# A change to a kernel

A Trainium2 kernel in Tile for eight cores. Each change is traced through the code before it is run; then its result is given, and at the end why.

## The inputs

From the reference program:

~~~python
kernel_name = 'mk_decoder_preln_d1_seqx_r4_0f9587'
~~~

The reference program's inputs, by name, type and shape, before any split over the cores:

~~~text
x: bfloat16 [4, 512, 512]
ctx_512: bfloat16 [4, 512, 128]
L0_attn_wq_w: bfloat16 [512, 512]
L0_attn_wq_b: bfloat16 [512]
L0_attn_wk_w: bfloat16 [512, 128]
L0_attn_wk_b: bfloat16 [128]
L0_attn_wv_w: bfloat16 [512, 128]
L0_attn_wv_b: bfloat16 [128]
L0_attn_o_w: bfloat16 [512, 512]
L0_attn_o_b: bfloat16 [512]
L0_xattn_W: bfloat16 [1, 256]
L0_xattn_b: bfloat16 [1]
L0_ffn_gate_w: bfloat16 [8, 512]
L0_ffn_w1: bfloat16 [8, 512, 704]
L0_ffn_w2: bfloat16 [8, 352, 512]
L0_ffn_sw1: bfloat16 [352, 512]
L0_ffn_sw2: bfloat16 [352, 512]
L0_ffn_sw3: bfloat16 [512, 352]
~~~

## The kernel

This version passes the check below.

~~~python
import numpy as np
from concourse import bass, mybir
from concourse.libnrt import PhysicalAddress, get_dma_mask_from_physical, logical_to_physical_core_id
BF = mybir.dt.bfloat16
F32 = mybir.dt.float32
AF = mybir.ActivationFunctionType
OP = mybir.AluOpType
ET = mybir.EngineType
NP_BF = mybir.dt.np(BF)
D = 512
T = 512
I = 352
E = 8
CH = ((0, 128), (128, 128), (256, 96))
EPS = 1e-5
def input_shard_spec():
    return {
        "x": (("core_a", "core_b"), None, None),
        "ctx_512": (("core_a", "core_b"), None, None),
    }
def _tables():
    half = 16
    inv = 1.0 / 10000.0 ** (np.arange(half, dtype=np.float32) / half)
    ang = np.arange(T, dtype=np.float32)[:, None] * inv[None, :]
    cos = np.tile(np.cos(ang), (1, 2)).astype(np.float32)
    sin = np.tile(np.sin(ang), (1, 2)).astype(np.float32)
    sin = sin * np.where(np.arange(32) < 16, -1.0, 1.0).astype(np.float32)[None, :]
    cs = np.concatenate([cos, sin], axis=1)
    kt = cs.reshape(4, 128, 64).transpose(1, 0, 2).reshape(128, 256)
    ident = np.eye(128, dtype=np.float32)
    per_half = []
    for h in range(2):
        own = cs.reshape(4, 2, 64, 64)[:, h]
        qt = own.reshape(2, 2, 64, 64).transpose(1, 2, 0, 3).reshape(128, 128)
        mask = np.where(np.arange(128)[:, None] <= (h * 64 + np.arange(64))[None, :], 0.0, -30000.0).astype(np.float32)
        per_half.append(np.concatenate([ident, kt, qt, mask], axis=1))
    return np.stack(per_half).astype(NP_BF)
class Clock:
    def __init__(self):
        self.free = {"pe": 1.9, "act": 1.6, "dve": 1.3, "pool": 0.6, "dma": 0.0, "sp": 0.3}
        self.w = {}
        self.r = {}
        self.rd = {}
        self.psum = set()
        self.held = set()
        self.prev = {}
        self.tags = {}
        self.cols = {}
    def key(self, ap):
        return ap.tensor.name
    def alloc(self, pool_name, bufs, tag, ap):
        lst = self.tags.setdefault((pool_name, tag), [])
        k = self.key(ap)
        if pool_name.startswith("ps"):
            self.psum.add(k)
        if len(lst) >= bufs:
            self.prev[k] = lst[-bufs]
        lst.append(k)
    def slot_free(self, pool_name, bufs, tag):
        lst = self.tags.get((pool_name, tag), [])
        if len(lst) >= bufs and lst[-bufs] in self.held:
            return 1.0e6
        return self.touched(lst[-bufs]) + 0.15 if len(lst) >= bufs else 0.0
    def hold(self, ap):
        self.held.add(self.key(ap))
    def drop(self, ap):
        self.held.discard(self.key(ap))
    def touched(self, k):
        return max(self.w.get(k, (0.0, ""))[0], self.r.get(k, 0.0))
    def avail(self, ap, eng="pe"):
        t, e = self.w.get(self.key(ap), (0.0, eng))
        if e == eng:
            return t + (0.12 if eng == "dve" else 0.0)
        return t + 0.19
    def op(self, eng, dur, reads, writes, cols=0.0):
        st = self.free[eng]
        for ap in reads:
            st = max(st, self.avail(ap, eng))
            k = self.key(ap)
            if k in self.psum and self.rd.get(k, eng) != eng:
                st = max(st, self.r.get(k, 0.0) + 0.15)
        for ap in writes:
            k = self.key(ap)
            st = max(st, self.r.get(k, 0.0))
            if k in self.prev:
                st = max(st, self.touched(self.prev.pop(k)) + 0.15)
        if eng == "pe":
            tick = int((st + 8.6) / 3.4133)
            if self.cols.get(tick - 1, 0) < 3060:
                dur *= 1.62
            self.cols[tick] = self.cols.get(tick, 0) + cols
        end = st + dur
        self.free[eng] = end
        for ap in reads:
            k = self.key(ap)
            self.r[k] = max(self.r.get(k, 0.0), end)
            self.rd[k] = eng
        for ap in writes:
            self.w[self.key(ap)] = (max(end, self.w.get(self.key(ap), (0.0, ""))[0]), eng)
        return end
def _n(ap):
    n = 1
    for d in ap.shape[1:]:
        n *= d
    return n
class Eng:
    def __init__(self, clock, name, real):
        self._c, self._name, self._real = clock, name, real
    def __getattr__(self, fn):
        real = getattr(self._real, fn)
        c, eng = self._c, self._name
        def call(*args, **kw):
            aps = {}
            if args:
                aps["out"] = args[0]
                for i, a_ in enumerate(args[1:]):
                    if hasattr(a_, "tensor"):
                        aps[i] = a_
            aps.update({k: v for k, v in kw.items() if hasattr(v, "tensor")})
            out = aps.pop("out")
            n = _n(out)
            writes = [out] + ([aps.pop("accum_out")] if "accum_out" in aps else [])
            reads = list(aps.values())
            wide = any(str(v.dtype).endswith("float32") for v in reads + [out] if _n(v) > 8)
            cols = 0.0
            if eng == "pe":
                dur = n / 1950.0
                cols = n * reads[-1].shape[0] / 128.0
                if n in (132, 256) and len(out.shape) == 3:
                    dur *= 1.8
            elif eng == "act":
                dur = 0.055 + n * 0.83e-3
            elif fn == "bn_stats":
                dur = 0.6
            elif eng == "dve":
                dur = 0.07 + n * (1.03e-3 if wide else 0.5e-3)
            elif fn == "memset":
                dur = 0.05 + n * 0.8e-3
            elif fn == "tensor_scalar":
                dur = 0.06 + n * 1.0e-3
            else:
                dur = 0.06 + n * 2.2e-3 if n > 4 else 0.5
            c.op(eng, dur, reads, writes, cols)
            return real(*args, **kw)
        return call
class Pool_:
    def __init__(self, clock, name, bufs, real):
        self.c, self.name, self.bufs, self.real = clock, name, bufs, real
    def tile(self, shape, dt, name, tag=None):
        kw = {} if tag is None else {"tag": tag}
        ap = self.real.tile(shape, dt, name=name, **kw)
        self.c.alloc(self.name, self.bufs, tag or name, ap)
        return ap
class Order:
    def __init__(self, clock, filler):
        self.c = clock
        self.streams = []
        self.filler = filler
        self.now = 0.0
    def add(self, gen):
        s = [gen, []]
        self.streams.append(s)
        self.step(s)
        return s
    def step(self, s):
        try:
            s[1] = next(s[0]) or []
        except StopIteration:
            self.streams.remove(s)
    def ready(self, s):
        t = 0.0
        gate = 0.0
        for x in s[1]:
            if isinstance(x, str):
                if x != "np":
                    gate = self.c.free[x] - 0.1
            elif callable(x):
                t = max(t, x())
            elif isinstance(x, tuple):
                t = max(t, x[0].c.slot_free(x[0].name, x[0].bufs, x[1]))
            else:
                t = max(t, self.c.avail(x))
        return max(t, min(gate, t + 0.6))
    def run(self, until=None):
        while self.streams:
            if until is not None and until():
                return
            now = self.now = max(self.now, self.c.free["pe"])
            r = [(self.ready(s), s) for s in self.streams]
            go = [s for t, s in r if t <= now + 0.04]
            pick = next((s for s in go if any(isinstance(x, str) for x in s[1])), go[0] if go else None)
            if pick is None:
                t, pick = min(r, key=lambda v: v[0])
                if self.filler is not None and t - now > 0.3:
                    self.filler(t - 0.15)
                self.now = max(now, t)
            self.step(pick)
def kernel(tc, ins, outs):
    nc = tc.nc
    with tc.manual_schedule(engines={ET.PE, ET.Activation, ET.DVE, ET.Pool}):
        _body(tc, nc, ins, outs[0])
def _body(tc, nc, ins, out):
    x, ctx = ins["x"], ins["ctx_512"]
    half_d = nc.inline_tensor(_tables(), name="half_tab")
    half_sp = nc.sync.partition_id() % 2
    half_dv = nc.vector.partition_id() % 2
    ck = Clock()
    pe, act, dve, gp = (Eng(ck, n, r) for n, r in (("pe", nc.tensor), ("act", nc.scalar), ("dve", nc.vector), ("pool", nc.gpsimd)))
    with (
        tc.sbuf_pool(name="sb", bufs=1) as sb,
        tc.sbuf_pool(name="wk", bufs=2) as wk_,
        tc.sbuf_pool(name="wa", bufs=8) as wa_,
        tc.psum_pool(name="psS", bufs=2) as psS_,
        tc.psum_pool(name="psM", bufs=2) as psM_,
        tc.psum_pool(name="psG", bufs=2) as psG_,
        tc.psum_pool(name="psY", bufs=1) as psY_,
    ):
        wk, wa = Pool_(ck, "wk", 2, wk_), Pool_(ck, "wa", 8, wa_)
        psS, psM, psG = Pool_(ck, "psS", 2, psS_), Pool_(ck, "psM", 2, psM_), Pool_(ck, "psG", 2, psG_)
        psY = Pool_(ck, "psY", 1, psY_)
        Y0_, Y1_ = (psY, "yp0"), (psY, "yp1")
        S_, M_, G_ = (psS, "S"), (psM, "misc"), (psG, "gu")
        def bank(name, slot=M_, dt=F32, shape=None):
            return slot[0].tile(shape or [128, 512], dt, name=name, tag=slot[1])
        def row(ap):
            return ap.rearrange("(o f) -> o f", o=1)
        def ld(q, out, in_, slow=1.0):
            eng = {"sp": nc.sync, "act": nc.scalar, "pool": nc.gpsimd}[q]
            eng.dma_start(out=out, in_=in_)
            cost = 0.5 if q == "pool" else 0.36
            qq = "pool" if q == "pool" else "sp"
            ck.free[qq] += cost
            size = 1
            for d in out.shape:
                size *= d
            st = max(ck.free["dma"], ck.free[qq] + 1.0)
            ck.free["dma"] = st + size * 2 / 330e3 * slow
            k = ck.key(out)
            ck.w[k] = (max(ck.w.get(k, (0.0, ""))[0], ck.free["dma"] + 0.9), "dma")
        xs = [sb.tile([128, D], BF, name=f"xs{j}", tag=f"xs{j}") for j in range(4)]
        ld("sp", xs[0][:], x[0, 0:128, :])
        ld("act", xs[1][:], x[0, 128:256, :])
        htab = sb.tile([128, 128 + 256 + 128 + 64], BF, name="htab")
        ld("sp", htab[:], half_d[bass.ds(half_sp, 1), :, :].rearrange("o p f -> (o p) f"))
        ident = htab[:, 0:128]
        ktab = htab[:, 128:384].rearrange("p (j s d) -> p j s d", j=4, s=2)
        qtab = htab[:, 384:512].rearrange("p (t s d) -> p t s d", t=2, s=2)
        mask = htab[:, 512:576]
        wkv = sb.tile([128, 4, 256], BF, name="wkv")
        ld("act", wkv[:, :, 0:128], ins["L0_attn_wk_w"].rearrange("(k p) f -> p k f", p=128), 2.0)
        ld("sp", wkv[:, :, 128:256], ins["L0_attn_wv_w"].rearrange("(k p) f -> p k f", p=128), 2.0)
        brow = sb.tile([1, 768], BF, name="brow")
        orow = sb.tile([1, 512], BF, name="orow")
        wx = sb.tile([128, 2], BF, name="wx")
        xb = sb.tile([128, 1], BF, name="xb")
        ld("pool", brow[:, 512:640], row(ins["L0_attn_wk_b"]))
        ld("pool", brow[:, 640:768], row(ins["L0_attn_wv_b"]))
        ld("pool", brow[:, 0:512], row(ins["L0_attn_wq_b"]))
        ld("pool", orow[:], row(ins["L0_attn_o_b"]))
        ld("pool", wx[:], ins["L0_xattn_W"].rearrange("o (c p) -> p (o c)", p=128))
        ld("pool", xb[:], row(ins["L0_xattn_b"]).broadcast_to([128, 1]))
        wq_s = sb.tile([128, 4, D], BF, name="wq_s")
        ld("act", wq_s[:], ins["L0_attn_wq_w"].rearrange("(k p) f -> p k f", p=128))
        for j in range(2, 4):
            ld("sp", xs[j][:], x[0, j * 128:(j + 1) * 128, :])
        ctxs = sb.tile([128, 4, 128], BF, name="ctxs")
        ld("sp", ctxs[:], ctx[0].rearrange("(j p) d -> p j d", p=128), 2.0)
        xo = sb.tile([128, 2, D], BF, name="xo")
        xr = x.rearrange("o (j hh r) f -> (o j) hh r f", hh=2, r=64)
        for t in range(2):
            for jj in range(2):
                ld("sp", xo[jj * 64:(jj + 1) * 64, t, :], xr[2 * t + jj, bass.ds(half_sp, 1), :, :].rearrange("o r f -> (o r) f"))
        gate = sb.tile([8, D], BF, name="gate")
        ld("sp", gate[:], ins["L0_ffn_gate_w"][:, :])
        wo_s = sb.tile([128, 4, D], BF, name="wo_s")
        ld("sp", wo_s[:], ins["L0_attn_o_w"].rearrange("(k p) f -> p k f", p=128))
        sw_raw = [sb.tile([128, 3, D], BF, name=f"sw_raw{w}") for w in range(2)]
        for w, nm in enumerate(("L0_ffn_sw1", "L0_ffn_sw2")):
            ld("sp", sw_raw[w][:, 0:2, :], ins[nm][0:256, :].rearrange("(k p) f -> p k f", p=128))
            ld("sp", sw_raw[w][0:96, 2, :], ins[nm][256:352, :])
        sw3_raw = sb.tile([128, 4, I], BF, name="sw3_raw")
        ld("sp", sw3_raw[:], ins["L0_ffn_sw3"].rearrange("(k p) f -> p k f", p=128))
        w1 = []
        w2 = []
        for e in range(E):
            w1.append(sb.tile([128, 4, 2 * I], BF, name=f"w1_{e}"))
            w2.append(sb.tile([128, 3, D], BF, name=f"w2_{e}"))
            ld("sp", w1[e][:], ins["L0_ffn_w1"][e].rearrange("(k p) f -> p k f", p=128))
            ld("sp", w2[e][:, 0:2, :], ins["L0_ffn_w2"][e, 0:256, :].rearrange("(k p) f -> p k f", p=128))
            ld("sp", w2[e][0:96, 2, :], ins["L0_ffn_w2"][e, 256:352, :])
        warm = sb.tile([128, 256], BF, name="warm")
        nc.vector.memset(warm[:], 0.25)
        ones = sb.tile([1, 128], BF, name="ones")
        nc.vector.memset(ones[:], 1.0)
        mhalf = sb.tile([128, 2], F32, name="mhalf")
        nc.vector.memset(mhalf[:], -0.5)
        vaug = [sb.tile([128, 2, 4, 33], BF, name=f"vaug{t}") for t in range(2)]
        actw = sb.tile([128, 1], F32, name="actw")
        nc.scalar.activation(out=actw[:], in_=mhalf[:, 0:1], func=AF.Exp)
        cwb = [sb.tile([128, E + 1, 128], BF, name=f"cwb{t}") for t in range(2)]
        krz = sb.tile([128, 2, 640], BF, name="krz")
        P = [[sb.tile([128, 2 * t + 2, 4, 128], BF, name=f"P{t}{b}") for b in range(2)] for t in range(2)]
        every = [sb.tile([128, 8, D], BF, name=f"every{t}") for t in range(2)]
        sink = psY.tile([128, D], F32, name="sink", tag="yp1")
        for t in range(2):
            nc.vector.memset(vaug[t][:], 1.0)
        for t in range(2):
            for b in range(2):
                nc.vector.memset(P[t][b][:, 2 * t + 1, :, 0:64], 0.0)
        nc.gpsimd.memset(krz[:].rearrange("p a b -> p (a b)").bitcast(F32), 0.0)
        ck.free["pool"] = 4.3
        for t in range(2):
            nc.vector.memset(cwb[t][:, 0, :], 0.5)
        ck.free["dve"] = 3.3
        ck.free["act"] = 3.1
        def dummies(until):
            while ck.free["pe"] < until and ck.cols.get(int((ck.free["pe"] + 8.6) / 3.4133), 0) < 3200:
                pe.matmul(sink[:, 0:256], warm[:, 0:128], warm[:, 0:256], start=True, stop=True)
        def evac(out, in_):
            n = _n(out)
            ta = max(ck.free["act"], ck.avail(in_, "act")) + n * 0.83e-3
            td = max(ck.free["dve"], ck.avail(in_, "dve")) + n * 0.55e-3
            if ta < td:
                act.copy(out=out, in_=in_)
            else:
                dve.tensor_copy(out=out, in_=in_)
        DV_, AC_, NP_ = "dve", "act", "np"
        def later(d):
            at = max(order.now, ck.free["pe"]) + d
            return lambda: at
        def rstd_of(var_ap, dst, n):
            ve = wk.tile([128, n], F32, name="ve")
            dve.tensor_scalar(out=ve[:], in0=var_ap, scalar1=EPS, scalar2=None, op0=OP.add)
            gp.tensor_tensor(out=dst, in0=ve[:], in1=mhalf[:, 0:n], op=OP.pow)
        xnT = [sb.tile([128, 4, 128], BF, name=f"xnT{j}") for j in range(4)]
        xown = [sb.tile([128, 4, 128], BF, name=f"xown{t}") for t in range(2)]
        kT = [sb.tile([128, 2, 4, 128], BF, name=f"kT{t}") for t in range(2)]
        qT = [sb.tile([128, 4, 128], BF, name=f"qT{t}") for t in range(2)]
        def stage_qkv(t):
            Q_ = (M_, G_)[t]
            st = sb.tile([128, 2, 6], F32, name=f"st{t}")
            mv = sb.tile([128, 2, 2], F32, name=f"mv{t}")
            xns = []
            if t == 0:
                rs = []
                for jj in range(2):
                    yield [xs[jj], DV_]
                    dve.bn_stats(out=st[:, jj, :], in_=xs[jj][:])
                    dve.bn_aggr(out=mv[:, jj, :], in_=st[:, jj, :])
                    rs.append(wk.tile([128, 1], F32, name=f"rs{jj}"))
                    rstd_of(mv[:, jj, 1:2], rs[jj][:], 1)
                for jj in range(2):
                    yield [rs[jj], DV_]
                    xn = sb.tile([128, D], BF, name=f"xn{jj}")
                    dve.tensor_scalar(out=xn[:], in0=xs[jj][:], scalar1=mv[:, jj, 0:1], scalar2=rs[jj][:],
                                      op0=OP.subtract, op1=OP.mult)
                    xns.append(xn)
            else:
                sm, nm, ss, ve, rr = (sb.tile([128, 2], F32, name=f"ln1_{q}") for q in range(5))
                for jj in range(2):
                    yield [xs[2 + jj], AC_]
                    xn = sb.tile([128, D], BF, name=f"xn{2 + jj}")
                    act.activation(out=xn[:], in_=xs[2 + jj][:], func=AF.Identity, accum_out=sm[:, jj:jj + 1])
                    xns.append(xn)
                yield [sm, NP_]
                gp.tensor_scalar(out=nm[:], in0=sm[:], scalar1=-1.0 / D, scalar2=None, op0=OP.mult)
                for jj in range(2):
                    yield [nm, AC_]
                    act.activation(out=xns[jj][:], in_=xs[2 + jj][:], func=AF.Square, bias=nm[:, jj:jj + 1], accum_out=ss[:, jj:jj + 1])
                yield [ss, NP_]
                gp.tensor_scalar(out=ve[:], in0=ss[:], scalar1=1.0 / D, scalar2=EPS, op0=OP.mult, op1=OP.add)
                gp.tensor_tensor(out=rr[:], in0=ve[:], in1=mhalf[:], op=OP.pow)
                for jj in range(2):
                    yield [rr, NP_]
                    gp.tensor_scalar(out=xns[jj][:], in0=xs[2 + jj][:], scalar1=nm[:, jj:jj + 1], scalar2=rr[:, jj:jj + 1], op0=OP.add, op1=OP.mult)
            for jj in range(2):
                yield [xns[jj], htab, Q_]
                tp = bank("tp", Q_, BF, [128, 4, 128])
                for k in range(4):
                    pe.transpose(tp[:, k, :], xns[jj][:, k * 128:(k + 1) * 128], ident)
                evac(xnT[2 * t + jj][:], tp[:])
                yield [xnT[2 * t + jj], DV_]
                dve.tensor_copy(out=xown[t][:, :, jj * 64:(jj + 1) * 64],
                                in_=xnT[2 * t + jj][:].rearrange("p k (h r) -> p k h r", h=2)[:, :, bass.ds(half_dv, 1), :].rearrange("p k h r -> p k (h r)"))
            yield [wkv, brow, Q_]
            kvp = bank("kvp", Q_)
            ck.hold(kvp)
            for jj in range(2):
                yield [xnT[2 * t + jj]]
                for k in range(4):
                    pe.matmul(kvp[:, jj * 256:(jj + 1) * 256], xnT[2 * t + jj][:, k, :], wkv[:, k, :], start=(k == 0), stop=False)
                pe.matmul(kvp[:, jj * 256:(jj + 1) * 256], ones[:], brow[:, 512:768], start=False, stop=True)
            qc = wk.tile([128, 16, 32], BF, name="qc")
            qs = wk.tile([128, 16, 32], BF, name="qs")
            qr = wk.tile([128, 4, 4, 32], BF, name="qr")
            kc = wk.tile([128, 2, 4, 32], BF, name="kc")
            ks = wk.tile([128, 2, 4, 32], BF, name="ks")
            kr = krz
            kr_d = kr[:].rearrange("p j (g r) -> p j g r", g=4)[:, :, :, 0:32]
            def q_proj():
                yield [xown[t], wq_s, Q_]
                qp = bank("qp", Q_)
                ck.hold(qp)
                for k in range(4):
                    if k == 2:
                        yield []
                    pe.matmul(qp[:], xown[t][:, k, :], wq_s[:, k, :], start=(k == 0), stop=False)
                pe.matmul(qp[:], ones[:], brow[:, 0:512], start=False, stop=True)
                return qp
            kt_ = ktab[:, 2 * t:2 * t + 2]
            ke = (dve, gp)[t]
            kvin = kvp
            if t == 1:
                kvin = sb.tile([128, D], BF, name="kv_sb", tag="xs1")
                yield [kvp, AC_]
                act.copy(out=kvin[:], in_=kvp[:])
                ck.drop(kvp)
            kv4 = kvin[:].rearrange("p (j s f) -> p j s f", j=2, s=2)
            kin = kv4[:, :, 0, :].rearrange("p j (g d) -> p j g d", g=4)
            if t == 0:
                qp = yield from q_proj()
            yield [kvin, (DV_, NP_)[t]]
            ke.tensor_tensor(out=kc[:], in0=kin, in1=kt_[:, :, 0:1, :].broadcast_to([128, 2, 4, 32]), op=OP.mult)
            for s_ in range(2):
                ke.tensor_tensor(out=ks[:, :, :, s_ * 16:(s_ + 1) * 16], in0=kin[:, :, :, (1 - s_) * 16:(2 - s_) * 16],
                                 in1=kt_[:, :, 1:2, s_ * 16:(s_ + 1) * 16].broadcast_to([128, 2, 4, 16]), op=OP.mult)
            ke.tensor_tensor(out=kr_d, in0=kc[:], in1=ks[:], op=OP.add)
            va = dict(out=vaug[t][:, :, :, 0:32], in_=kv4[:, :, 1, :].rearrange("p j (g d) -> p j g d", g=4))
            if t == 0:
                act.copy(**va)
                ck.drop(kvp)
            else:
                gp.tensor_copy(**va)
                qp = yield from q_proj()
            qin = qp
            if t == 1:
                qin = sb.tile([128, D], BF, name="q_sb", tag="xs0")
                yield [qp, AC_]
                act.copy(out=qin[:], in_=qp[:])
                ck.drop(qp)
            src = qin[:].rearrange("p (h d) -> p h d", h=16)
            yield [qin, DV_]
            dve.tensor_tensor(out=qc[:], in0=src, in1=qtab[:, t, 0:1, :].broadcast_to([128, 16, 32]), op=OP.mult)
            yield [kr, Q_]
            tk = bank("tk", Q_, BF, [128, 2, 4, 128])
            for jj in range(2):
                for g in range(4):
                    pe.transpose(tk[:, jj, g, :], kr[:, jj, g * 128:(g + 1) * 128], ident)
            act.copy(out=kT[t][:], in_=tk[:])
            for s_ in range(2):
                yield [DV_]
                dve.tensor_tensor(out=qs[:, :, s_ * 16:(s_ + 1) * 16], in0=src[:, :, (1 - s_) * 16:(2 - s_) * 16],
                                  in1=qtab[:, t, 1:2, s_ * 16:(s_ + 1) * 16].broadcast_to([128, 16, 16]), op=OP.mult)
            ck.drop(qp)
            yield [DV_]
            dve.tensor_tensor(out=qr[:].rearrange("p c g d -> p g c d"), in0=qc[:].rearrange("p (g c) d -> p g c d", g=4),
                              in1=qs[:].rearrange("p (g c) d -> p g c d", g=4), op=OP.add)
            yield [qr, Q_]
            tq = bank("tq", Q_, BF, [128, 4, 128])
            for c in range(4):
                pe.transpose(tq[:, c, :], qr[:, c].rearrange("p g d -> p (g d)"), ident)
            evac(qT[t][:], tq[:])
        scale = 1.0 / float(np.sqrt(np.float32(32)))
        attn = [sb.tile([128, D], BF, name=f"attn{t}") for t in range(2)]
        def stage_attn(t):
            nkb = 2 * t + 2
            mb = mask[:, None, :].broadcast_to([128, 4, 64])
            def pv_of(g):
                Pg = P[t][g % 2]
                pv = bank("pv")
                for c in range(4):
                    for kb in range(nkb):
                        pe.matmul(pv[:, c * 33:(c + 1) * 33], Pg[:, kb, c, :], vaug[kb // 2][:, kb % 2, g, :],
                                  start=(kb == 0), stop=(kb == nkb - 1))
                pv3 = pv[:, 0:132].rearrange("p (c d) -> p c d", c=4)
                rc = wk.tile([128, 4, 1], F32, name="rc")
                dve.reciprocal(out=rc[:], in_=pv3[:, :, 32:33])
                dve.tensor_tensor(out=attn[t][:, g * 128:(g + 1) * 128].rearrange("p (c d) -> p c d", c=4),
                                  in0=pv3[:, :, 0:32], in1=rc[:].broadcast_to([128, 4, 32]), op=OP.mult)
            for g in range(4):
                Pg = P[t][g % 2]
                for kb in range(nkb):
                    yield [kT[kb // 2], qT[t], S_]
                    S = psS.tile([128, 4, 128], F32, name="S", tag="S")
                    diag = kb - 2 * t
                    lo_q = 64 if diag == 1 else 0
                    pe.matmul(S[:, :, lo_q:128], kT[kb // 2][:, kb % 2, g, :], qT[t][:, :, lo_q:128], start=True, stop=(diag < 0))
                    if diag >= 0:
                        pe.matmul(S[:, :, diag * 64:diag * 64 + 64], ident, mb, start=False, stop=True)
                    act.activation(out=Pg[:, kb, :, lo_q:128], in_=S[:, :, lo_q:128], func=AF.Exp, scale=scale)
                    if kb == 1 and g > 0:
                        yield [P[t][(g - 1) % 2], M_]
                        pv_of(g - 1)
            state[f"attn{t}"] = True
            yield [P[t][1], M_]
            pv_of(3)
        t2 = [sb.tile([128, D], BF, name=f"t2_{t}") for t in range(2)]
        ctxT = sb.tile([128, 4, 2, 64], BF, name="ctxT")
        gateT = sb.tile([128, 4, 8], BF, name="gateT")
        def stage_sig():
            yield [ctxs, G_]
            tp = bank("tpc", G_, BF, [128, 4, 128])
            for j in range(4):
                pe.transpose(tp[:, j, :], ctxs[:, j, :], ident)
            act.copy(out=ctxT[:].rearrange("p j h r -> p j (h r)"), in_=tp[:])
            cto = sb.tile([128, 4, 64], BF, name="cto")
            dve.tensor_copy(out=cto[:], in_=ctxT[:, :, bass.ds(half_dv, 1), :].rearrange("p j h r -> p j (h r)"))
            yield [gate, G_]
            tg = bank("tg", G_, BF, [128, 4, 8])
            for k in range(4):
                pe.transpose(tg[:, k, :], gate[:, k * 128:(k + 1) * 128], ident[0:8, 0:8])
            act.copy(out=gateT[:], in_=tg[:])
            yield [cto, G_, wx, xb]
            si = bank("si", G_)
            for t in range(2):
                pe.matmul(si[:, t:t + 1], cto[:, 2 * t:2 * t + 2, :].rearrange("p j r -> p (j r)"), wx[:, 0:1], start=True, stop=True)
            bias = sb.tile([128, 2], F32, name="sgb")
            dve.tensor_scalar(out=bias[:], in0=si[:, 0:2], scalar1=xb[:], scalar2=0.5, op0=OP.add, op1=OP.mult)
            yield [G_]
            sj = bank("sj", G_)
            ck.hold(sj)
            pe.matmul(sj[:], wx[:, 1:2].broadcast_to([128, 128]), ctxT[:].rearrange("p j h r -> p (j h r)"), start=True, stop=True)
            for t in range(2):
                yield [bias, sj, AC_]
                act.activation(out=t2[t][:], in_=sj[:], func=AF.Tanh, bias=bias[:, t:t + 1], scale=0.5)
                gp.tensor_scalar(out=t2[t][:], in0=t2[t][:], scalar1=0.3, scalar2=0.3, op0=OP.mult, op1=OP.add)
            ck.drop(sj)
        sw1T = sb.tile([128, 4, 2 * I], BF, name="sw1T")
        sw3T = sb.tile([128, 3, D], BF, name="sw3T")
        state = {}
        def idle():
            return min(ck.free["dve"], ck.free["act"]) - 0.2
        def stage_shared_w():
            for w in range(2):
                for i, (o, n) in enumerate(CH):
                    yield [sw_raw[w], Y0_, idle]
                    tp = bank("tps", Y0_, BF, [128, 4, 128])
                    for k in range(4):
                        pe.transpose(tp[:, k, 0:n], sw_raw[w][0:n, i, k * 128:(k + 1) * 128], ident[0:n, 0:n])
                    evac(sw1T[:, :, w * I + o:w * I + o + n], tp[:, :, 0:n])
            for i, (o, n) in enumerate(CH):
                yield [sw3_raw, Y0_, idle]
                tp = bank("tps3", Y0_, BF, [128, 4, 128])
                for k in range(4):
                    pe.transpose(tp[0:n, k, :], sw3_raw[:, k, o:o + n], ident)
                evac(sw3T[0:n, i, :].rearrange("p (k h) -> p k h", k=4), tp[0:n])
            state["shared"] = True
        x2 = [sb.tile([128, D], F32, name=f"x2_{t}") for t in range(2)]
        cc2 = [sb.tile([128, 1], F32, name=f"cc2_{t}") for t in range(2)]
        hT = [sb.tile([128, 4, 128], BF, name=f"hT{t}") for t in range(2)]
        def stage_mid(t):
            yield [xo, M_, orow]
            op = bank("op")
            ck.hold(op)
            pe.matmul(op[:], ident, xo[:, t, :], start=True, stop=False)
            pe.matmul(op[:], ones[:], orow[:], start=False, stop=False)
            yield [attn[t], M_]
            tp = bank("tpa", M_, BF, [128, 4, 128])
            for k in range(4):
                pe.transpose(tp[:, k, :], attn[t][:, k * 128:(k + 1) * 128], ident)
            aT = wk.tile([128, 4, 128], BF, name="aT")
            evac(aT[:], tp[:])
            yield [aT, wo_s]
            for k in range(4):
                pe.matmul(op[:], aT[:, k, :], wo_s[:, k, :], start=False, stop=(k == 3))
            x1 = op
            yield [op, DV_]
            st = wk.tile([128, 6], F32, name="st2")
            mv = wk.tile([128, 2], F32, name="mv2")
            r = wk.tile([128, 1], F32, name="r2")
            dve.bn_stats(out=st[:], in_=x1[:])
            dve.bn_aggr(out=mv[:], in_=st[:])
            rstd_of(mv[:, 1:2], r[:], 1)
            yield [r, t2[t], DV_]
            a = wk.tile([128, 1], F32, name="a2")
            dve.tensor_scalar(out=a[:], in0=r[:], scalar1=0.4, scalar2=1.0, op0=OP.mult, op1=OP.add)
            dve.scalar_tensor_tensor(out=x2[t][:], in0=x1[:], scalar=a[:], in1=t2[t][:], op0=OP.mult, op1=OP.add)
            ck.drop(op)
            st3 = wk.tile([128, 6], F32, name="st3")
            mv3 = wk.tile([128, 2], F32, name="mv3")
            r3 = wk.tile([128, 1], F32, name="r3")
            dve.bn_stats(out=st3[:], in_=x2[t][:])
            dve.bn_aggr(out=mv3[:], in_=st3[:])
            rstd_of(mv3[:, 1:2], r3[:], 1)
            dve.tensor_scalar(out=cc2[t][:], in0=r[:], scalar1=mv[:, 0:1], scalar2=-0.4, op0=OP.mult, op1=OP.mult)
            yield [r3, DV_]
            hi = wk.tile([128, D], BF, name="hi")
            dve.tensor_scalar(out=hi[:], in0=x2[t][:], scalar1=mv3[:, 0:1], scalar2=r3[:], op0=OP.subtract, op1=OP.mult)
            yield [hi, M_]
            tph = bank("tph", M_, BF, [128, 4, 128])
            for k in range(4):
                pe.transpose(tph[:, k, :], hi[:, k * 128:(k + 1) * 128], ident)
            evac(hT[t][:], tph[:])
            state[f"h{t}"] = True
            lo = wk.tile([128, D], BF, name="lo")
            xf = wk.tile([128, D], F32, name="xf")
            yield [DV_]
            dve.tensor_scalar(out=xf[:], in0=x2[t][:], scalar1=mv3[:, 0:1], scalar2=r3[:], op0=OP.subtract, op1=OP.mult)
            yield [DV_]
            dve.tensor_tensor(out=lo[:], in0=xf[:], in1=hi[:], op=OP.subtract)
            yield [lo, M_]
            tpl = bank("tpl", M_, BF, [128, 4, 128])
            for k in range(4):
                pe.transpose(tpl[:, k, :], lo[:, k * 128:(k + 1) * 128], ident)
            loT = wk.tile([128, 4, 128], BF, name="loT")
            evac(loT[:], tpl[:])
            yield [loT, hT[t], gateT, M_]
            lg = bank("lg")
            ck.hold(lg)
            for k in range(4):
                pe.matmul(lg[:, 0:8], hT[t][:, k, :], gateT[:, k, :], start=(k == 0), stop=False)
            for k in range(4):
                pe.matmul(lg[:, 0:8], loT[:, k, :], gateT[:, k, :], start=False, stop=(k == 3))
            yield [lg, DV_]
            mx = wk.tile([128, 8], F32, name="mx")
            dve.max(out=mx[:], in_=lg[:, 0:8])
            nmx = wk.tile([128, 1], F32, name="nmx")
            dve.tensor_scalar(out=nmx[:], in0=mx[:, 0:1], scalar1=-1.0, scalar2=None, op0=OP.mult)
            ex = wk.tile([128, 8], F32, name="ex")
            se = wk.tile([128, 1], F32, name="se")
            act.activation(out=ex[:], in_=lg[:, 0:8], func=AF.Exp, bias=nmx[:], scale=1.0, accum_out=se[:])
            ck.drop(lg)
            yield [se, DV_]
            rse = wk.tile([128, 1], F32, name="rse")
            dve.reciprocal(out=rse[:], in_=se[:])
            sc = wk.tile([128, 8], F32, name="sc")
            dve.tensor_scalar(out=sc[:], in0=ex[:], scalar1=rse[:], scalar2=None, op0=OP.mult)
            ms = wk.tile([128, 8], F32, name="ms")
            dve.max(out=ms[:], in_=sc[:])
            den = wk.tile([128, 1], F32, name="den")
            dve.tensor_scalar(out=den[:], in0=ms[:, 0:1], scalar1=ms[:, 1:2], scalar2=1e-20, op0=OP.add, op1=OP.add)
            dve.reciprocal(out=den[:], in_=den[:])
            mk = wk.tile([128, 8], F32, name="mk")
            dve.tensor_scalar(out=mk[:], in0=sc[:], scalar1=ms[:, 1:2], scalar2=den[:], op0=OP.is_ge, op1=OP.mult)
            cw = wk.tile([128, 8], BF, name="cw")
            dve.scalar_tensor_tensor(out=cw[:], in0=sc[:], scalar=0.5, in1=mk[:], op0=OP.mult, op1=OP.mult)
            for hf in range(2):
                yield [cw, M_]
                cb = bank("cb")
                for e in range(4):
                    pe.matmul(cb[:, e * 128:(e + 1) * 128], cw[:, hf * 4 + e:hf * 4 + e + 1].broadcast_to([128, 128]), ident,
                              start=True, stop=True)
                evac(cwb[t][:, hf * 4 + 1:hf * 4 + 5, :], cb[:].rearrange("p (e q) -> p e q", e=4))
            state[f"cw{t}"] = True
        def w_in(e):
            return sw1T if e == E else w1[e]
        def w_out(e):
            return sw3T if e == E else w2[e]
        oS = [sb.tile([128, D], BF, name=f"oS{t}") for t in range(2)]
        def ffn_streams(t, es):
            jobs = []
            for a in range(0, len(es), 2):
                pair = es[a:a + 2]
                for e in pair:
                    jobs.append([(e, 0), (e, 1)])
                jobs.append([(e, 2) for e in pair])
            total = sum(len(j) for j in jobs)
            filled, warmed, unscaled, ready = [], [], [], []
            live = {"up": True, "th": True}
            def scale_act(job, ac, n):
                as_ = wa.tile([128, 256], BF, name="as_")
                e, w = (job[0][0] + 1) % (E + 1), 128 * len(job)
                if all(q == E for q, _ in job):
                    gp.tensor_scalar(out=as_[0:n, 0:w], in0=ac[0:n, 0:w], scalar1=0.5, scalar2=None, op0=OP.mult)
                else:
                    if job[0][0] == job[-1][0]:
                        cb = cwb[t][0:n, e:e + 1, :].broadcast_to([n, len(job), 128])
                    else:
                        cb = cwb[t][0:n, e:e + 2, :]
                    gp.tensor_tensor(out=as_[0:n, 0:w].rearrange("p (s q) -> p s q", q=128),
                                     in0=ac[0:n, 0:w].rearrange("p (s q) -> p s q", q=128), in1=cb, op=OP.mult)
                ready.append((job, as_, n))
            def flush():
                while unscaled and (f"cw{t}" in state or all(e == E for e, _ in unscaled[0][0])):
                    scale_act(*unscaled.pop(0))
            def slots():
                return [G_] + ([S_] if "attn1" in state else [])
            def free_slot():
                return min(ck.slot_free(p.name, p.bufs, tag) for p, tag in slots())
            def up():
                for job in jobs:
                    yield [free_slot, hT[t], lambda: 0.0 if f"h{t}" in state else 1.0e6,
                           lambda: 0.0 if len(unscaled) + len(ready) + len(filled) + len(warmed) < 7 else 1.0e6] + [w_in(e) for e, _ in job]
                    gu = bank("gu", min(slots(), key=lambda q: ck.slot_free(q[0].name, q[0].bufs, q[1])))
                    ck.hold(gu)
                    n = CH[job[0][1]][1]
                    for s_, (e, i) in enumerate(job):
                        o = CH[i][0]
                        for part in range(2):
                            if s_ + part > 0:
                                yield []
                            dst = gu[0:n, part * 256 + s_ * 128:part * 256 + (s_ + 1) * 128]
                            for k in range(4):
                                pe.matmul(dst, w_in(e)[:, k, part * I + o:part * I + o + n], hT[t][:, k, :],
                                          start=(k == 0), stop=(k == 3))
                    filled.append((job, gu, n))
                live["up"] = False
            def tanh_():
                while live["up"] or filled:
                    yield [lambda: 0.0 if filled else 1.0e6 if live["up"] else 0.0, NP_]
                    if not filled:
                        break
                    yield [filled[0][1], AC_]
                    job, gu, n = filled.pop(0)
                    w = 128 * len(job)
                    th = wk.tile([128, 256], BF, name="th")
                    act.activation(out=th[0:n, 0:w], in_=gu[0:n, 0:w], func=AF.Tanh, scale=0.5)
                    warmed.append((job, gu, n, th))
                live["th"] = False
            def gate_():
                while live["th"] or warmed or unscaled:
                    yield [lambda: 0.0 if warmed or (unscaled and f"cw{t}" in state) else 1.0e6 if live["th"] or unscaled else 0.0, NP_]
                    flush()
                    if not warmed:
                        continue
                    yield [warmed[0][3], DV_]
                    job, gu, n, th = warmed.pop(0)
                    w = 128 * len(job)
                    sg = wk.tile([128, 256], F32, name="sg")
                    dve.scalar_tensor_tensor(out=sg[0:n, 0:w], in0=th[0:n, 0:w], scalar=1.0, in1=gu[0:n, 0:w], op0=OP.add, op1=OP.mult)
                    ac = wa.tile([128, 256], BF, name="ac")
                    dve.tensor_tensor(out=ac[0:n, 0:w], in0=sg[0:n, 0:w], in1=gu[0:n, 256:256 + w], op=OP.mult)
                    ck.drop(gu)
                    unscaled.append((job, ac, n))
                    flush()
            def down():
                yp = None
                n_down = 0
                while n_down < total:
                    yield [lambda: max([ck.avail(ready[0][1])] + [ck.avail(w_out(e)) for e, _ in ready[0][0]]) if ready else 1.0e6]
                    if yp is None:
                        yp = psY.tile([128, D], F32, name=f"yacc{t}", tag=f"yp{t}")
                    job, as_, n = ready.pop(0)
                    for s_, (e, i) in enumerate(job):
                        pe.matmul(yp[:], as_[0:n, s_ * 128:(s_ + 1) * 128], w_out(e)[0:n, i, :],
                                  start=(n_down == 0), stop=(n_down == total - 1))
                        n_down += 1
                yield [yp, DV_]
                dve.scalar_tensor_tensor(out=oS[t][:], in0=x2[t][:], scalar=cc2[t][:], in1=yp[:], op0=OP.add, op1=OP.add)
                state[f"o{t}"] = True
            return [tanh_(), gate_(), down(), up()]
        ov = out.rearrange("b (t jj hh r) f -> b t jj hh r f", t=2, jj=2, hh=2, r=64)
        def stage_out(cc, t):
            recv = cc.sems[t]
            for arm in tc.SwitchCoreId([ET.Pool], n=128):
                lg = arm.logical
                rank = lg % 8
                root = PhysicalAddress.from_phys(logical_to_physical_core_id(lg - rank, arm.node_id_4, trn_type="TRN2"))
                m = get_dma_mask_from_physical(arm.pa.phys, root.phys)
                cc.remote_dma(every[t][:, rank, :], oS[t][:], remote_sem=recv, pid=root.pnc, routing_id=root.rid, dma_engine_mask=m)
                if rank == 0:
                    tot = 0
                    for r in range(8):
                        src = PhysicalAddress.from_phys(logical_to_physical_core_id(lg + r, arm.node_id_4, trn_type="TRN2"))
                        tot += bin(get_dma_mask_from_physical(src.phys, root.phys)).count("1")
                    cc.wait_inc(recv, tot, acquire=[every[t][:]])
            for jj in range(2):
                for hh in range(2):
                    nc.sync.dma_start(out=ov[:, t, jj, hh].rearrange("b r f -> r b f"),
                                      in_=every[t][jj * 64:(jj + 1) * 64].rearrange("p (b hh) f -> p b hh f", hh=2)[:, :, hh, :])
        order = Order(ck, dummies)
        def chain(t):
            yield from stage_qkv(t)
            if t == 1:
                yield [lambda: 0.0 if "attn0" in state else 1.0e6]
            yield from stage_attn(t)
            yield from stage_mid(t)
        def clear():
            for t in range(2):
                ev = every[t][:].rearrange("p e f -> p (e f)").bitcast(F32)
                for q in range(4):
                    yield [lambda: ck.free["pool"] + 0.05, NP_]
                    gp.memset(ev[:, q * 512:(q + 1) * 512], 0.0)
            state["clear"] = True
        dummies(6.0)
        order.add(chain(0))
        order.add(stage_sig())
        order.add(chain(1))
        order.add(stage_shared_w())
        order.add(clear())
        order.run(until=lambda: all(k in state for k in ("h0", "shared", "clear")))
        order.filler = None
        with tc.collective(replica_groups=[list(range(8))], shared_outs=[every[0][:], every[1][:]], sems=2) as cc:
            for t in range(2):
                for g in ffn_streams(t, [E] + list(range(E))):
                    order.add(g)
            order.run(until=lambda: "o0" in state)
            stage_out(cc, 0)
            order.run()
            stage_out(cc, 1)
~~~

## The check

Each version is built for the chip and then run in the instruction-level simulator with its race detector on. The run must end, and the outputs must be finite and agree with the reference within bounds. A version can fail by a data race, a semaphore race, a deadlock, NaN or inf, wrong values, a read of memory that it has not written, or a refusal by the build. The simulator fills memory that was never written with NaN and refuses most reads of bytes that still belong to an earlier tile. Tile gives a tile its slot at its first write; tiles of one tag take their slots in the order in which the code first writes them, while other ready work may be reordered; a deadlock over slots is found when the kernel is built.

## Change 1, to the kernel above

~~~diff
--- before.py
+++ after.py
@@ -13,6 +13,7 @@
 E = 8
 CH = ((0, 128), (128, 128), (256, 96))
 EPS = 1e-5
+QLIM, KLIM = 370.0, 553.0
 def input_shard_spec():
     return {
         "x": (("core_a", "core_b"), None, None),
@@ -333,6 +334,7 @@
             dve.tensor_scalar(out=ve[:], in0=var_ap, scalar1=EPS, scalar2=None, op0=OP.add)
             gp.tensor_tensor(out=dst, in0=ve[:], in1=mhalf[:, 0:n], op=OP.pow)
         xnT = [sb.tile([128, 4, 128], BF, name=f"xnT{j}") for j in range(4)]
+        kr_of, qr_of = {}, {}
         xown = [sb.tile([128, 4, 128], BF, name=f"xown{t}") for t in range(2)]
         kT = [sb.tile([128, 2, 4, 128], BF, name=f"kT{t}") for t in range(2)]
         qT = [sb.tile([128, 4, 128], BF, name=f"qT{t}") for t in range(2)]
@@ -419,7 +421,7 @@
             kin = kv4[:, :, 0, :].rearrange("p j (g d) -> p j g d", g=4)
             if t == 0:
                 qp = yield from q_proj()
-            yield [kvin, (DV_, NP_)[t]]
+            yield [kvin, (DV_, NP_)[t], lambda: 0.0 if t == 0 or "sq0" in state else 1.0e6]
             ke.tensor_tensor(out=kc[:], in0=kin, in1=kt_[:, :, 0:1, :].broadcast_to([128, 2, 4, 32]), op=OP.mult)
             for s_ in range(2):
                 ke.tensor_tensor(out=ks[:, :, :, s_ * 16:(s_ + 1) * 16], in0=kin[:, :, :, (1 - s_) * 16:(2 - s_) * 16],
@@ -447,6 +449,7 @@
                 for g in range(4):
                     pe.transpose(tk[:, jj, g, :], kr[:, jj, g * 128:(g + 1) * 128], ident)
             act.copy(out=kT[t][:], in_=tk[:])
+            kr_of[t] = kr_d
             for s_ in range(2):
                 yield [DV_]
                 dve.tensor_tensor(out=qs[:, :, s_ * 16:(s_ + 1) * 16], in0=src[:, :, (1 - s_) * 16:(2 - s_) * 16],
@@ -455,11 +458,38 @@
             yield [DV_]
             dve.tensor_tensor(out=qr[:].rearrange("p c g d -> p g c d"), in0=qc[:].rearrange("p (g c) d -> p g c d", g=4),
                               in1=qs[:].rearrange("p (g c) d -> p g c d", g=4), op=OP.add)
+            qr_of[t] = qr
             yield [qr, Q_]
             tq = bank("tq", Q_, BF, [128, 4, 128])
             for c in range(4):
                 pe.transpose(tq[:, c, :], qr[:, c].rearrange("p g d -> p (g d)"), ident)
             evac(qT[t][:], tq[:])
+        over = [sb.tile([128, 2], F32, name=f"over{t}") for t in range(2)]
+        flag = [sb.tile([1, 1], mybir.dt.int32, name=f"flag{t}") for t in range(2)]
+        def stage_range(t):
+            yield [qT[t], kT[t], NP_]
+            sq = sb.tile([128, 24, 32], BF, name="sq", tag="sq")
+            gp.tensor_tensor(out=sq[:, 16:24, :].rearrange("p (j g) d -> p j g d", j=2), in0=kr_of[t], in1=kr_of[t], op=OP.mult)
+            qf = qr_of[t][:].rearrange("p c g d -> p (c g) d")
+            gp.tensor_tensor(out=sq[:, 0:16, :], in0=qf, in1=qf, op=OP.mult)
+            state[f"sq{t}"] = True
+            yield [sq, DV_]
+            nrm = wk.tile([128, 24], F32, name="nrm")
+            dve.tensor_reduce(out=nrm[:], in_=sq[:], op=OP.add, axis=mybir.AxisListType.X)
+            mx = wk.tile([128, 2], F32, name="nmax")
+            dve.tensor_reduce(out=mx[:, 0:1], in_=nrm[:, 0:16], op=OP.max, axis=mybir.AxisListType.X)
+            dve.tensor_reduce(out=mx[:, 1:2], in_=nrm[:, 16:24], op=OP.max, axis=mybir.AxisListType.X)
+            dve.tensor_scalar(out=over[t][:, 0:1], in0=mx[:, 0:1], scalar1=1.0 / QLIM, scalar2=None, op0=OP.mult)
+            dve.tensor_scalar(out=over[t][:, 1:2], in0=mx[:, 1:2], scalar1=1.0 / KLIM, scalar2=None, op0=OP.mult)
+            if t == 1:
+                dve.tensor_tensor(out=over[1][:, 1:2], in0=over[1][:, 1:2], in1=over[0][:, 1:2], op=OP.max)
+            bad = wk.tile([128, 1], BF, name="bad")
+            dve.tensor_scalar(out=bad[:], in0=over[t][:, 0:1], scalar1=over[t][:, 1:2], scalar2=1.0, op0=OP.max, op1=OP.is_gt)
+            yield [bad, Y0_ if t == 0 else M_]
+            cnt = bank("cnt", Y0_ if t == 0 else M_)
+            pe.matmul(cnt[0:1, 0:1], bad[:], warm[:, 0:1], start=True, stop=True)
+            dve.tensor_scalar(out=flag[t][:], in0=cnt[0:1, 0:1], scalar1=4.0, scalar2=None, op0=OP.mult)
+            state[f"flag{t}"] = True
         scale = 1.0 / float(np.sqrt(np.float32(32)))
         attn = [sb.tile([128, D], BF, name=f"attn{t}") for t in range(2)]
         def stage_attn(t):
@@ -494,6 +524,43 @@
             state[f"attn{t}"] = True
             yield [P[t][1], M_]
             pv_of(3)
+        def guarded_attn(t):
+            nkb = 2 * t + 2
+            n = nkb * 128
+            fl = nc.values_load(flag[t][:], engines=[ET.PE, ET.Activation, ET.DVE], min_val=0, max_val=128)
+            with tc.If(fl != 0):
+                mz = [wk.tile([128, 128], BF, name=f"mz{d}") for d in range(2)]
+                big = 1.0e30 / 30000.0
+                nc.vector.memset(mz[0][:], 0.0)
+                nc.vector.memset(mz[1][:], -1.0e30)
+                for d in range(2):
+                    nc.vector.tensor_scalar(out=mz[d][:, d * 64:(d + 1) * 64], in0=mask, scalar1=big, scalar2=None, op0=OP.mult)
+                Pq, PT = P[t][1], P[t][0]
+                for g in range(4):
+                    for c in range(4):
+                        S = psS.tile([128, 512], F32, name="Sg", tag="S")
+                        for tb in range(t + 1):
+                            last = tb == t
+                            nc.tensor.matmul(S[:, tb * 256:(tb + 1) * 256], qT[t][:, c, :], kT[tb][:, :, g, :], start=True, stop=not last)
+                        for d in range(2):
+                            lo = (2 * t + d) * 128
+                            nc.tensor.matmul(S[:, lo:lo + 128], mz[d][:], ident, start=False, stop=(d == 1))
+                        m = wk.tile([128, 1], F32, name="gm")
+                        nc.vector.tensor_reduce(out=m[:], in_=S[:, 0:n], op=OP.max, axis=mybir.AxisListType.X)
+                        nc.vector.tensor_scalar(out=m[:], in0=m[:], scalar1=-scale, scalar2=None, op0=OP.mult)
+                        nc.scalar.activation(out=Pq[:, :, 0, :], in_=S[:, 0:n].rearrange("p (b q) -> p b q", b=nkb), func=AF.Exp,
+                                             bias=m[:], scale=scale)
+                        tp = bank("gtp", M_, BF, [128, 4, 128])
+                        for kb in range(nkb):
+                            nc.tensor.transpose(tp[:, kb, :], Pq[:, kb, 0, :], ident)
+                        nc.scalar.copy(out=PT[:, :, 0, :], in_=tp[:, 0:nkb, :])
+                        pv = bank("gpv", M_)
+                        for kb in range(nkb):
+                            nc.tensor.matmul(pv[:, 0:33], PT[:, kb, 0, :], vaug[kb // 2][:, kb % 2, g, :], start=(kb == 0), stop=(kb == nkb - 1))
+                        rc = wk.tile([128, 1], F32, name="grc")
+                        nc.vector.reciprocal(out=rc[:], in_=pv[:, 32:33])
+                        nc.vector.tensor_scalar(out=attn[t][:, g * 128 + c * 32:g * 128 + (c + 1) * 32], in0=pv[:, 0:32],
+                                                scalar1=rc[:], scalar2=None, op0=OP.mult)
         t2 = [sb.tile([128, D], BF, name=f"t2_{t}") for t in range(2)]
         ctxT = sb.tile([128, 4, 2, 64], BF, name="ctxT")
         gateT = sb.tile([128, 4, 8], BF, name="gateT")
@@ -584,7 +651,7 @@
             rstd_of(mv3[:, 1:2], r3[:], 1)
             dve.tensor_scalar(out=cc2[t][:], in0=r[:], scalar1=mv[:, 0:1], scalar2=-0.4, op0=OP.mult, op1=OP.mult)
             yield [r3, DV_]
-            hi = wk.tile([128, D], BF, name="hi")
+            hi = sb.tile([128, D], BF, name="hi")
             dve.tensor_scalar(out=hi[:], in0=x2[t][:], scalar1=mv3[:, 0:1], scalar2=r3[:], op0=OP.subtract, op1=OP.mult)
             yield [hi, M_]
             tph = bank("tph", M_, BF, [128, 4, 128])
@@ -592,8 +659,8 @@
                 pe.transpose(tph[:, k, :], hi[:, k * 128:(k + 1) * 128], ident)
             evac(hT[t][:], tph[:])
             state[f"h{t}"] = True
-            lo = wk.tile([128, D], BF, name="lo")
-            xf = wk.tile([128, D], F32, name="xf")
+            lo = sb.tile([128, D], BF, name="lo")
+            xf = sb.tile([128, D], F32, name="xf")
             yield [DV_]
             dve.tensor_scalar(out=xf[:], in0=x2[t][:], scalar1=mv3[:, 0:1], scalar2=r3[:], op0=OP.subtract, op1=OP.mult)
             yield [DV_]
@@ -602,7 +669,7 @@
             tpl = bank("tpl", M_, BF, [128, 4, 128])
             for k in range(4):
                 pe.transpose(tpl[:, k, :], lo[:, k * 128:(k + 1) * 128], ident)
-            loT = wk.tile([128, 4, 128], BF, name="loT")
+            loT = sb.tile([128, 4, 128], BF, name="loT")
             evac(loT[:], tpl[:])
             yield [loT, hT[t], gateT, M_]
             lg = bank("lg")
@@ -763,7 +830,10 @@
             yield from stage_qkv(t)
             if t == 1:
                 yield [lambda: 0.0 if "attn0" in state else 1.0e6]
+            order.add(stage_range(t))
             yield from stage_attn(t)
+            yield [attn[t], lambda: 0.0 if f"flag{t}" in state else 1.0e6]
+            guarded_attn(t)
             yield from stage_mid(t)
         def clear():
             for t in range(2):
~~~

### Trace

1. Hunks in order.
 - Constants `QLIM, KLIM`.
 - Dicts `kr_of, qr_of`.
 - A gate on `"sq0" in state` before the key rotation of `stage_qkv`.
 - `kr_of[t] = kr_d` (a view of `krz`) and `qr_of[t] = qr`.
 - `stage_range`: `sq` in pool `sb`, `nrm`, `nmax` and `bad` in `wk`, `cnt` in `yp0` or `misc`, and `over[t]`, `flag[t]`.
 - `guarded_attn`: a register load on PE, Activation and DVE, then a `tc.If` with `Sg` on PSUM tag `S`, `gtp` and `gpv` on `misc`, and `P[t][0..1]` reused.
 - `hi`, `lo`, `xf`, `loT` move from `wk` (2 slots) to `sb` (1 slot).
 - `chain` adds the range stream and calls `guarded_attn(t)` before `stage_mid(t)`.

2. Is `krz` overwritten by t=1 before the t=0 squares read it? `kr_of[0]` is that shared buffer. The new gate holds t=1 before `kc`, and `state["sq0"]` is set after both `gp.tensor_tensor` calls on `sq`. The read of `krz` therefore precedes `ke.tensor_tensor(out=kr_d, ...)` in code, and Tile orders the write behind it. For t=1 nothing later writes `krz`. Closed.

3. Can that gate stall for ever in `Order`? `stage_range(0)` is added once `stage_qkv(0)` returns, and needs only `qT[0]` and `kT[0]`, both emitted. At the gate chain(1) has already run `ck.drop(kvp)`, so it holds no PSUM slot. Closed.

4. Shapes of the range test. `sq[:, 16:24, :]` becomes [128,2,4,32], equal to `kr_d`. `qr` viewed as `p (c g) d` is [128,16,32]. `nrm` [128,24] is a sum to F32. GpSimd touches SBUF only, as PSUM is closed to it. `cnt[0:1,0:1]` is `bad`.T times 0.25, and times 4.0 gives an integer 0..128 for `flag`. The bound is sqrt(370·553)·0.1768, about 80; exp(80) is near 5.5e34, and 512 such terms stay below fp32's maximum.

5. Slots of the new SBUF tiles. `sq` has one slot; sq1 waits for the `nrm` reduce of t=0, which precedes the t=0 flag. `hi` has one slot: hi(1) needs the last reader of hi(0), the `lo` subtract, which mid(0) emits shortly after `h0`. mid(1) starts after attn(1) and gets there later on the clock's figures. Growth is negative: 5 KiB per partition saved, about 1.5 KiB plus 1 KiB plus small change added. No space question.

6. Arithmetic inside the `If`. For t=1 tb=0 writes columns 0–255 with start, then tb=1 writes 256–511 with start. The Trainium skill's PSUM page says `first_mm` clears the bits of the whole bank but not data, so the tb=0 scores, already complete, survive. The mask matmuls at 256 and 384 find bits set by tb=1 and add. `mz[0]` masks columns 0–63 with the triangle; `mz[1]` puts -1e30 on columns 0–63 and the triangle on 64–127. This matches the causal layout. `Pq[:, :, 0, :]` is [128,nkb,128], `tp` likewise, and `gpv` uses 33 columns with the ones column. The values are sound if the block runs.

7. Engines inside the `If`: only PE, Activation and DVE, the same three that load `flag`. Pool has no work in it. Closed.

8. PSUM slots of guarded_attn(0). Tag `S` is used meanwhile only by `stage_attn`, where each `S` is read by its Exp with no `yield` between. On `misc`, each `pv` is read in the same step; t=1 projections use `G_`. No tile there waits for a reader later in code. `cnt` for t=0 on `yp0` is read at once. Closed.

9. PSUM slots of guarded_attn(1). The call sits behind `yield [attn[t], lambda: ... f"flag{t}"]`. That list names neither `S_` nor `M_`, although every other allocator in the code waits on its slot, and `slot_free` returns 1.0e6 for a held tile. Who can hold one at that moment? `slots()` in the FFN adds `S_` as soon as `"attn1" in state`, and `stage_attn(1)` sets that before its last `yield [P[t][1], M_]` and `pv_of(3)`. There are thus two yields between `attn1` and `guarded_attn(1)` during which `up()` can take an `S` slot with `ck.hold(gu)`.

10. Has the FFN begun by then? It is added once `h0`, `shared` and `clear` are set. attn(1) has 16 Exps of 512 columns, about 0.48 µs each, 7.7 µs at least, plus evacuations on the same engine. It also starts later than before: its keys now wait for `sq0`, about 1.8 µs of Pool time (1.19 + 0.62), then about 2.5 µs of Pool rotation. mid(0) reaches `h0` roughly 6 to 7 µs after attn(0). So `h0` probably falls inside attn(1). `clear` is 8 memsets near 0.46 µs, and `shared` has nine steps gated by `idle`; both plausibly end earlier. The FFN is then probably live when `attn1` is set.

11. What happens with a live `gu`? `up()` yields between its matmul groups, and the readers (`tanh_`, `gate_`) are separate streams. When the scheduler picks chain(1), `gu` may be unfinished, and its tanh and the two DVE products come later in code. `guarded_attn(1)` then emits 16 `Sg` tiles on the same two slots in one uninterrupted block. An `Sg` that needs the slot of `gu` waits for DVE readers queued behind the block's own DVE work under `manual_schedule`. DVE in the block waits on `Sg`, so the wait closes on itself. The static instructions exist whatever `flag` holds, so the build would meet it.

12. How sure is it? With two `gu` on tag `S` the cycle is certain. The gap between `attn1` and the call spans the last Exp, 16 small matmuls and two DVE operations, roughly 1.5 µs, against about 1 µs per FFN job. One or two live `gu` are plausible. `misc` has the same exposure: `lg` or `op` of mid(0) is held across yields, and `gtp`/`gpv` check nothing.

13. Weighing. The range test, the masks, the `krz` gate and the moved tiles all close. The one open fault is the second guarded block, which takes PSUM tiles from `S` and `misc` without waiting on held ones, while the FFN may hold `S`. It is schedule-dependent but likely on the clock's own figures. The forecast is a slot deadlock found at build time, with a fair chance that the streams happen to leave the slots free.

Verdict before the run: it deadlocks (chance of passing: 40 in 100).

### Result

The version passed the check.

## Why change 1 passed

A near version was refused by the build:

~~~text
ValueError: Not enough space for pool "wa" with 8 kb per partition, max_allocated=0 in MemoryType.SB. There was 6.65625 kb per partition left
Pool allocated at kernel.py:258
~~~

From that version to this one:

~~~diff
--- before.py
+++ after.py
@@ -652,5 +652,5 @@
             dve.tensor_scalar(out=cc2[t][:], in0=r[:], scalar1=mv[:, 0:1], scalar2=-0.4, op0=OP.mult, op1=OP.mult)
             yield [r3, DV_]
-            hi = wk.tile([128, D], BF, name="hi")
+            hi = sb.tile([128, D], BF, name="hi")
             dve.tensor_scalar(out=hi[:], in0=x2[t][:], scalar1=mv3[:, 0:1], scalar2=r3[:], op0=OP.subtract, op1=OP.mult)
             yield [hi, M_]
@@ -660,6 +660,6 @@
             evac(hT[t][:], tph[:])
             state[f"h{t}"] = True
-            lo = wk.tile([128, D], BF, name="lo")
-            xf = wk.tile([128, D], F32, name="xf")
+            lo = sb.tile([128, D], BF, name="lo")
+            xf = sb.tile([128, D], F32, name="xf")
             yield [DV_]
             dve.tensor_scalar(out=xf[:], in0=x2[t][:], scalar1=mv3[:, 0:1], scalar2=r3[:], op0=OP.subtract, op1=OP.mult)
@@ -670,5 +670,5 @@
             for k in range(4):
                 pe.transpose(tpl[:, k, :], lo[:, k * 128:(k + 1) * 128], ident)
-            loT = wk.tile([128, 4, 128], BF, name="loT")
+            loT = sb.tile([128, 4, 128], BF, name="loT")
             evac(loT[:], tpl[:])
             yield [loT, hT[t], gateT, M_]
~~~

The first tight place is SBUF. Pool `wa` holds `as_` and `ac`, 512 B each in 8 slots, which is the 8 KiB of the message. The near version left 6.65625 KiB, 1.34375 KiB short. The three printed hunks move four tiles from `wk` (2 slots) to `sb` (1 slot): `hi` 1 KiB, `lo` 1 KiB, `xf` 2 KiB, `loT` 1 KiB. That frees 5 KiB, so 3.65625 KiB remains after `wa`. The rule, that a pool reserves every slot, comes from the message.

One slot brings a second risk: `hi` of t=1 must wait for the last read of t=0, `in1=hi[:]`. Both uses come from `stage_mid`. The build found no cycle, so the emitted order put the t=0 readers first. No explicit gate states this.

The riskiest new allocation is `Sg` in `guarded_attn(1)`, which does not wait on `S_`. The result shows only that the emitted order closed no cycle. Likely no unread `gu` held tag `S` there. The `krz` hazard is closed by the `"sq0" in state` gate.

On a chip. No chip run of this version is shown, and a pass in the simulator leaves that open.

The trace in hindsight. The forecast went wrong. "An `Sg` that needs the slot of `gu` waits" becomes a cycle only if an unread `gu` holds tag `S` at the call. Step 12 admitted this, yet the forecast stayed a deadlock. No step ran `Order` as far as the call. `pick` goes to ready streams with a string entry first, then to the earliest added, and the FFN streams are added after chain(1). That favours chain(1) over `up()` when both are ready, though it does not exclude `up()` while chain(1) waits.

Step 9's claim that every other allocator waits on its slot is false: `down()` takes `yacc` with no slot entry. Step 10 counted 16 Exps of 512 columns. With `lo_q = 64` at `diag == 1`, four have 256, so the sum is about 6.8 µs, not 7.7. Its 2.5 µs of Pool rotation also counts the `gp.tensor_copy(**va)`; the rotation of the keys alone is about 1.9 µs on the clock's figures.

Step 5 was right that the net growth is negative. It missed that the moves were what made `wa` fit, and settled the one-slot order by timing alone.

To carry over. When a change adds tiles and also cuts slots elsewhere, total both in bytes, and check that each one-slot tile's last reader is emitted before its next first write. Call a held PSUM tile a deadlock only after showing that it is still unread where the later tiles of its tag are allocated.
